# A change to a kernel

A Trainium2 kernel in Tile for eight cores. Each change is traced through the code before it is run; then its result is given, and at the end why.

## The inputs

From the reference program:

~~~python
kernel_name = 'mk_cond_seq_d1_seqx_r4_5a38b0'
_drawn_inputs = setup_float32
def setup_float32(seed: int=0):
    np.random.seed(seed)
    _w = jnp.asarray
    def _rec_inputs():
        import jax
        import jax.numpy as jnp
        _rk = jax.random.key(0)
        x = -0.0003929 + 0.9999 * jax.random.normal(jax.random.fold_in(_rk, 1), (16, 256, 256), jnp.float32)
        _lenS = 256 - jax.random.randint(jax.random.fold_in(_rk, 7), (16,), 0, max(1, 256 // 4) + 1, jnp.int32)
        _lenS2 = 256 - jax.random.randint(jax.random.fold_in(_rk, 8), (16,), 0, max(1, 256 // 4) + 1, jnp.int32)
        cond_256 = -0.0209273 + 1.04763 * jax.random.normal(jax.random.fold_in(_rk, 11), (16, 64), jnp.float32)
        return (x, cond_256)
    x, cond_256 = _rec_inputs()
    def _L0_cond_setup():
        import jax, jax.numpy as jnp
        import numpy as np
        EPS = 1e-06
        def act_quant(x):
            scale = 127.0 / jnp.clip(jnp.max(jnp.abs(x), axis=-1, keepdims=True), 1e-05, None)
            return jnp.clip(jnp.round(x * scale), -128.0, 127.0) / scale
        def weight_quant(w):
            scale = 1.0 / jnp.clip(jnp.mean(jnp.abs(w)), 1e-05, None)
            return jnp.clip(jnp.round(w * scale), -1.0, 1.0) / scale
        key = jax.random.key(0)
        k0, k1, k2, k3, k4 = jax.random.split(key, 5)
        B, S, D, FF, C = (4, 1024, 256, 1024, 64)
        return {'x': jax.random.normal(k0, (B, S, D), jnp.float32), 'cond': jax.random.normal(k1, (B, C), jnp.float32), 'norm_w': jax.random.normal(k2, (D, C), jnp.float32) * 0.02, 'up_w': jax.random.normal(k3, (2 * FF, D), jnp.float32) * 0.02, 'down_w': jax.random.normal(k4, (D, FF), jnp.float32) * 0.02}
    _L0_cond_all = _L0_cond_setup()
    _L0_cond_in = {k: v for k, v in _L0_cond_all.items() if k in ('norm_w', 'up_w', 'down_w')}
    del _L0_cond_all
    return {'x': x, 'cond_256': cond_256, 'L0_cond_norm_w': _L0_cond_in['norm_w'], 'L0_cond_up_w': _L0_cond_in['up_w'], 'L0_cond_down_w': _L0_cond_in['down_w']}
def setup_float32(seed=0):
    import zlib
    import numpy as np
    out = dict(_drawn_inputs(seed))
    spreads = {}
    factors = {'cond_256': 8.0, 'L0_cond_norm_w': 8.0}
    for name, (base, spread) in spreads.items():
        noise = np.random.default_rng([zlib.crc32(name.encode()), seed]).standard_normal(out[name].shape)
        drawn = base * np.exp(spread * noise) if base else spread * noise
        out[name] = jnp.asarray(drawn.astype(out[name].dtype))
    for name, factor in factors.items():
        out[name] = (out[name] * factor).astype(out[name].dtype)
    return out
def setup_inputs():
    return {k: jnp.asarray(v).astype(jnp.bfloat16) for k, v in setup_float32(0).items()}
~~~

## The kernel

This version passes the check below.

~~~python
import contextlib
import concourse.bass as bass
import concourse.tile as tile
from concourse import mybir
from concourse.libnrt import PhysicalAddress, logical_to_physical_core_id
from concourse.masks import make_identity
from concourse.replica_groups import get_dma_mask_from_physical
BF16 = mybir.dt.bfloat16
FP16 = mybir.dt.float16
FP32 = mybir.dt.float32
ACT = mybir.ActivationFunctionType
ALU = mybir.AluOpType
AX = mybir.AxisListType
CORES = 8
NT = 4
OFF = 1536.0
def input_shard_spec():
    eight = ("core_a", "core_b", "hbm")
    return {"x": (eight, None, None), "cond_256": (eight, None)}
def kernel(tc, ins, outs):
    nc = tc.nc
    E = mybir.EngineType
    x, cond = ins["x"], ins["cond_256"]
    norm_w, up_w, down_w = ins["L0_cond_norm_w"], ins["L0_cond_up_w"], ins["L0_cond_down_w"]
    out_v = outs[0][:, :, :].rearrange("(r b) (p k) d -> b k p r d", r=CORES, p=128)
    with (
        tc.sbuf_pool(name="const", bufs=1) as cp,
        tc.sbuf_pool(name="work", bufs=3) as wp,
        tc.psum_pool(name="pt", bufs=2) as pt,
        tc.psum_pool(name="pu", bufs=4) as pu,
        tc.psum_pool(name="py", bufs=2) as py,
        contextlib.ExitStack() as stack,
    ):
        def const(name, shape, dt=FP32):
            return cp.tile([128] + shape, dt, name=name)
        groups = [((0, 4), (4, 8))] * (NT - 1) + [((0, 4), (4, 6), (6, 8))]
        slot = {(j, g): i for i, (j, g) in enumerate((j, g) for j in range(NT) for g in groups[j])}
        recv = {
            (j, (lo, hi)): const(f"recv{j}{lo}", [hi - lo, 256], BF16) for j, (lo, hi) in slot
        }
        shared = {key: r[:, key[1][0] == 0 :, :] for key, r in recv.items()}
        out_sb = [recv[j, (0, 4)][:, 0, :] for j in range(NT)]
        x_sb = const("x_sb", [2, 2, 256], BF16)
        nw_sb = const("nw_sb", [2, 64], BF16)
        cd_sb = const("cd_sb", [2, 64], BF16)
        upT = {f0: const(f"upT{f0}", [2, 512], BF16) for f0 in (0, 4, 8, 12)}
        dnT = const("dnT", [8, 256], BF16)
        zero = const("zero", [512], BF16)
        id_b = const("id_b", [128], BF16)
        ones = const("ones", [128])
        nhalf = const("nhalf", [1])
        half = const("half", [1])
        noff = const("noff", [1])
        warm = const("warm", [1])
        prod = const("prod", [64])
        sc = {(dt, b): const(f"sc{dt}{b}", [1]) for dt in range(2) for b in range(2)}
        hT = {(dt, b): const(f"hT{dt}{b}", [2, 128], BF16) for dt in range(2) for b in range(2)}
        ssq = [const(f"ssq{j}", [1]) for j in range(NT)]
        junk = const("junk", [256], BF16)
        junk2 = const("junk2", [4, 256], BF16)
        ms = [const(f"ms{j}", [1]) for j in range(NT)]
        rstd = [const(f"rstd{j}", [2]) for j in range(2)]
        fl2 = [const(f"fl2{j}", [1]) for j in range(NT)]
        am = {(j, ch): const(f"am{j}{ch}", [1]) for j in range(NT) for ch in range(2)}
        fl = [const(f"fl{j}", [1]) for j in range(NT)]
        asum = [const(f"asum{h}", [1]) for h in range(2)]
        mean = const("mean", [1])
        wsc = const("wsc", [1])
        ta = [const(f"ta{h}", [4, 256], FP16) for h in range(2)]
        wqT = [const(f"wqT{h}", [4, 256], FP16) for h in range(2)]
        neg = const("neg", [128], FP16)
        s4 = [const(f"s4{h}", [2, 256], FP16) for h in range(2)]
        s01 = const("s01", [256], FP16)
        s1 = [const(f"s1{h}", [256], FP16) for h in range(2)]
        hq = [const(f"hq{j}", [1024], BF16) for j in range(NT)]
        dg = [const(f"dg{j}", [128], BF16) for j in range(NT)]
        sb = [const(f"sb{j}", [1], BF16) for j in range(NT)]
        bm = [const(f"bm{j}", [1]) for j in range(NT)]
        rb = [const(f"rb{j}", [1]) for j in range(NT)]
        isb = [const(f"isb{j}", [1]) for j in range(NT)]
        u = [const(f"u{j}", [1]) for j in range(2)]
        rr = [const(f"rr{j}", [1], BF16) for j in range(2)]
        dx = [const(f"dx{j}", [128], BF16) for j in range(2)]
        inv = [const(f"inv{j}", [1]) for j in range(NT)]
        qT = [[const(f"qT{j}{h}", [4, 128], FP16) for h in range(2)] for j in range(NT)]
        psx, pvg, gg, psy = {}, {}, {}, {}
        def load_up(f0):
            nc.sync.dma_start_transpose(upT[f0][:], up_w[f0 * 128 : f0 * 128 + 512, :])
        def load_dn():
            nc.sync.dma_start_transpose(dnT[:], down_w[:, :])
        def warm_mm(n):
            pw = py.tile([128, 512], FP32, name="pw", tag="y")
            for _ in range(n):
                nc.tensor.matmul(pw[:], zero[:, 0:128], zero[:], start=True, stop=True)
        def square(j):
            nc.scalar.activation(
                junk[:], x_sb[:, j // 2, j % 2, :], ACT.Square, accum_out=ssq[j][:]
            )
        def up_half(j, ch, which):
            ps = pu.tile([128, 512], FP32, name="p" + which, tag="u")
            pvg[j, ch, which] = ps
            f0 = 4 * ch + (8 if which == "g" else 0)
            for dt in range(2):
                nc.tensor.matmul(
                    ps[:], hT[dt, j // 2][:, j % 2, :], upT[f0][:, dt, :],
                    start=dt == 0, stop=dt == 1,
                )
        def up_mm(j, ch):
            up_half(j, ch, "g")
            up_half(j, ch, "v")
        def gelu(j, ch):
            g = wp.tile([128, 512], FP32, name="g")
            gg[j, ch] = g
            nc.scalar.activation(g[:], pvg[j, ch, "g"][:], ACT.Gelu, scale=rstd[j // 2][:, j % 2 : j % 2 + 1])
        def mult(j, ch):
            nc.vector.tensor_tensor(
                hq[j][:, ch * 512 : (ch + 1) * 512], pvg[j, ch, "v"][:], gg[j, ch][:], ALU.mult
            )
        def absmax(j, ch):
            nc.vector.tensor_reduce(
                am[j, ch][:], hq[j][:, ch * 512 : (ch + 1) * 512],
                AX.X, ALU.max, apply_absolute_value=True,
            )
        def small(j):
            s_max(j)
            s_rcp(j)
            s_diag(j)
        def s_max(j):
            nc.vector.scalar_tensor_tensor(
                bm[j][:], am[j, 0][:], am[j, 1][:], fl[j][:], ALU.max, ALU.max
            )
        def s_rcp(j):
            nc.vector.reciprocal(rb[j][:], bm[j][:])
        def s_diag(j):
            nc.vector.tensor_scalar(dg[j][:], id_b[:], rb[j][:], 127.0, ALU.mult, ALU.mult)
        def s_b(j):
            nc.vector.tensor_scalar_mul(sb[j][:], rb[j][:], 127.0)
        def s_isb(j):
            nc.vector.reciprocal(isb[j][:], sb[j][:])
        def s_inv(j):
            nc.vector.scalar_tensor_tensor(
                inv[j][:], isb[j][:], mean[:], rstd[j // 2][:, j % 2 : j % 2 + 1],
                ALU.mult, ALU.mult,
            )
        def quant_mm(j, h):
            pool, tag = (pt, "t") if j < 2 else (pu, "u")
            pq = pool.tile([128, 4, 128], FP32, name="pq", tag=tag)
            for k in range(4):
                f = h * 4 + k
                nc.tensor.matmul(
                    pq[:, k, :], hq[j][:, f * 128 : (f + 1) * 128], dg[j][:],
                    start=True, stop=True,
                )
            return pq
        def round_a(j, h, pq):
            nc.scalar.activation(qT[j][h][:], pq[:], ACT.Copy, bias=OFF)
        def unoff_p(j, h):
            nc.gpsimd.tensor_scalar(qT[j][h][:], qT[j][h][:], 1.0, -OFF, ALU.mult, ALU.add)
        def round_v(j, h, pq):
            nc.vector.tensor_scalar_add(qT[j][h][:], pq[:], OFF)
        def quant(j):
            for h in range(2):
                round_a(j, h, quant_mm(j, h))
        started = set()
        def y_mm(j, lhsT, rhs, stop):
            if j not in started:
                psy[j] = py.tile([128, 256], FP32, name="ps_y", tag="y")
            nc.tensor.matmul(psy[j][:], lhsT, rhs, start=j not in started, stop=stop)
            started.add(j)
        def y_half(j, h, stop=False, ks=range(4)):
            for k in ks:
                y_mm(j, qT[j][h][:, k, :], wqT[h][:, k, :], stop and k == 3)
        def y_corr(j, term, stop=False):
            y_mm(j, neg[:], term[:], stop)
        def fin(j):
            nc.vector.scalar_tensor_tensor(
                out_sb[j][:], psy[j][:], inv[j][:], x_sb[:, j // 2, j % 2, :], ALU.mult, ALU.add
            )
        def mk_u(j):
            nc.vector.tensor_scalar(u[j][:], fl[j][:], wsc[:], 1e5, ALU.mult, ALU.mult)
        def s_r(j):
            nc.vector.tensor_tensor(rr[j][:], sb[j][:], u[j][:], ALU.mult)
        def s_rinv(j):
            nc.vector.reciprocal(inv[j][:], rr[j][:])
        def mk_dx(j):
            nc.gpsimd.tensor_tensor(
                dx[j][:], id_b[:], rr[j][:].broadcast_to([128, 128]), ALU.mult
            )
        def y_x(j, stop=False):
            y_mm(j, dx[j][:], x_sb[:, j // 2, j % 2, :], stop)
        def fin_a(j):
            nc.scalar.activation(out_sb[j][:], psy[j][:], ACT.Copy, scale=inv[j][:])
        def mk_rstd(j):
            nc.vector.tensor_scalar(ms[j][:], ssq[j][:], 1.0 / 256.0, 1e-6, ALU.mult, ALU.add)
            nc.gpsimd.tensor_tensor(rstd[j // 2][:, j % 2 : j % 2 + 1], ms[j][:], nhalf[:], ALU.pow)
        def mk_floor(j):
            nc.gpsimd.tensor_scalar(fl2[j][:], ms[j][:], 1e-10, 1.0, ALU.mult, ALU.mult)
            nc.gpsimd.tensor_tensor(fl[j][:], fl2[j][:], half[:], ALU.pow)
        def scale_col(dt, b):
            nc.vector.tensor_tensor_reduce(
                prod[:], nw_sb[:, dt, :], cd_sb[:, b, :], 1.0, 1.0, ALU.mult, ALU.add,
                sc[dt, b][:],
            )
        def scale_x(dt, b):
            nc.vector.tensor_scalar_mul(hT[dt, b][:], psx[b][:, dt], sc[dt, b][:])
        def trans_x(b):
            ps = pt.tile([128, 2, 2, 128], BF16, name="psx", tag="t")
            psx[b] = ps
            for dt in range(2):
                for k in range(2):
                    nc.tensor.transpose(
                        ps[:, dt, k, :], x_sb[:, b, k, dt * 128 : (dt + 1) * 128], id_b[:]
                    )
        def abs_dn(h):
            nc.scalar.activation(
                junk2[:], dnT[:, 4 * h : 4 * h + 4, :], ACT.Abs, accum_out=asum[h][:]
            )
        def ternary_a(h, eng):
            eng.tensor_scalar(
                ta[h][:], dnT[:, h * 4 : h * 4 + 4, :], wsc[:], OFF, ALU.mult, ALU.add
            )
        def ternary_b(h):
            nc.scalar.activation(wqT[h][:], ta[h][:], ACT.Sign, bias=noff[:])
        def wsum_half(h):
            nc.gpsimd.tensor_tensor(s4[h][:], wqT[h][:, 0:2, :], wqT[h][:, 2:4, :], ALU.add)
        def wsum(h):
            nc.gpsimd.tensor_tensor(s1[h][:], s4[h][:, 0, :], s4[h][:, 1, :], ALU.add)
        def wsum_all():
            nc.gpsimd.tensor_tensor(s01[:], s1[0][:], s1[1][:], ALU.add)
        def gather(j):
            for arm in tc.SwitchCoreId([E.Pool, E.SP], n=128):
                base = arm.logical - arm.logical % 8
                rank = arm.logical % 8
                phys = [
                    logical_to_physical_core_id(base + r, arm.node_id_4, trn_type="TRN2")
                    for r in range(8)
                ]
                masks = [get_dma_mask_from_physical(p, phys[0]) for p in phys]
                if rank == 0:
                    if j == 0:
                        cc.wait_entry_barrier(synchronizes=list(shared.values()))
                    b, k = j // 2, j % 2
                    for lo, hi in groups[j]:
                        recvd = recv[j, (lo, hi)]
                        inc = sum(m.bit_count() for m in masks[max(lo, 1) : hi])
                        cc.wait_inc(cc.sems[slot[j, (lo, hi)]], inc, acquire=[shared[j, (lo, hi)]])
                        nc.sync.dma_start(
                            out=out_v[b, k, :, lo:hi, :], in_=recvd[:]
                        )
                else:
                    pa = PhysicalAddress.from_phys(phys[0], node_id=arm.node_id_4)
                    to = next(g for g in groups[j] if g[0] <= rank < g[1])
                    cc.remote_dma(
                        recv[j, to][:, rank - to[0], :], out_sb[j][:],
                        remote_sem=cc.sems[slot[j, to]], pid=pa.pnc, routing_id=pa.rid,
                        dma_engine_mask=masks[rank], local_sem=cc.sems[len(slot)],
                    )
                    if j == NT - 1:
                        cc.wait_inc(
                            cc.sems[len(slot)], NT * masks[rank].bit_count(),
                            acquire_for_writing=[o[:] for o in out_sb], block_collective=True,
                        )
        with tc.manual_schedule(engines={E.PE, E.Activation, E.DVE, E.SP, E.Pool}):
            nc.sync.dma_start(
                out=x_sb[:], in_=x[:, :, :].rearrange("b (p k) d -> p b k d", p=128)
            )
            nc.scalar.dma_start(out=cd_sb[:], in_=cond[:, :].partition_broadcast(128))
            nc.gpsimd.dma_start(out=nw_sb[:], in_=norm_w[:, :].rearrange("(t p) c -> p t c", p=128))
            load_up(8)
            load_up(0)
            load_dn()
            load_up(12)
            load_up(4)
            nc.vector.memzero(zero[:])
            nc.vector.memset(warm[:], 0.0)
            nc.scalar.activation(warm[:], warm[:], ACT.Gelu)
            make_identity(nc, id_b[:])
            nc.vector.memset(nhalf[:], -0.5)
            nc.vector.memset(half[:], 0.5)
            nc.vector.memset(noff[:], -OFF)
            nc.vector.memset(ones[:], 1.0)
            nc.vector.memset(neg[:], -OFF)
            warm_mm(5)
            trans_x(0)
            trans_x(1)
            warm_mm(1)
            square(0)
            scale_col(0, 0)
            mk_rstd(0)
            scale_col(1, 0)
            scale_x(0, 0)
            scale_x(1, 0)
            square(1)
            mk_rstd(1)
            scale_col(0, 1)
            scale_col(1, 1)
            scale_x(0, 1)
            scale_x(1, 1)
            square(2)
            mk_rstd(2)
            square(3)
            mk_rstd(3)
            for j in range(4):
                mk_floor(j)
            up_mm(0, 0)
            gelu(0, 0)
            up_mm(1, 0)
            gelu(1, 0)
            mult(0, 0)
            up_mm(2, 0)
            gelu(2, 0)
            absmax(0, 0)
            mult(1, 0)
            up_mm(3, 0)
            abs_dn(0)
            mult(2, 0)
            absmax(1, 0)
            gelu(3, 0)
            absmax(2, 0)
            abs_dn(1)
            mult(3, 0)
            up_mm(0, 1)
            gelu(0, 1)
            absmax(3, 0)
            ps_m = py.tile([128, 1], FP32, name="ps_m", tag="y")
            for h in range(2):
                nc.tensor.matmul(ps_m[:], ones[:], asum[h][:], start=h == 0, stop=h == 1)
            nc.vector.tensor_scalar(mean[:], ps_m[:], 1.0 / 262144.0, 1e-5, ALU.mult, ALU.max)
            nc.vector.reciprocal(wsc[:], mean[:])
            mult(0, 1)
            up_mm(1, 1)
            gelu(1, 1)
            ternary_a(0, nc.gpsimd)
            ternary_a(1, nc.gpsimd)
            cc = stack.enter_context(
                tc.collective(
                    replica_groups=[list(range(CORES))],
                    shared_outs=list(shared.values()),
                    sems=len(slot) + 1,
                )
            )
            absmax(0, 1)
            ternary_b(0)
            wsum_half(0)
            wsum(0)
            up_mm(2, 1)
            gelu(2, 1)
            mk_u(0)
            s_max(0)
            mk_u(1)
            s_rcp(0)
            s_diag(0)
            up_half(3, 1, "g")
            pq = [quant_mm(0, 0), quant_mm(0, 1)]
            mult(1, 1)
            up_half(3, 1, "v")
            round_a(0, 0, pq[0])
            round_a(0, 1, pq[1])
            unoff_p(0, 1)
            ternary_b(1)
            y_half(0, 0)
            absmax(1, 1)
            s_b(0)
            s_max(1)
            s_r(0)
            s_rcp(1)
            s_rinv(0)
            s_diag(1)
            mk_dx(0)
            pq = [quant_mm(1, 0), quant_mm(1, 1)]
            wsum_half(1)
            mult(2, 1)
            round_a(1, 0, pq[0])
            absmax(2, 1)
            gelu(3, 1)
            y_corr(0, s1[0])
            y_half(0, 1)
            y_x(0, True)
            fin_a(0)
            round_a(1, 1, pq[1])
            y_corr(1, s1[0])
            y_half(1, 0)
            s_b(1)
            s_max(2)
            s_r(1)
            s_rcp(2)
            s_rinv(1)
            s_diag(2)
            mk_dx(1)
            wsum(1)
            gather(0)
            wsum_all()
            mult(3, 1)
            pq = [quant_mm(2, 0), quant_mm(2, 1)]
            absmax(3, 1)
            y_half(1, 1)
            y_x(1)
            y_corr(1, s1[1], True)
            round_a(2, 0, pq[0])
            round_a(2, 1, pq[1])
            fin_a(1)
            gather(1)
            s_b(2)
            s_max(3)
            s_isb(2)
            s_rcp(3)
            s_inv(2)
            s_diag(3)
            y_half(2, 0)
            y_half(2, 1, ks=(0, 1))
            pq = [quant_mm(3, 0), quant_mm(3, 1)]
            y_half(2, 1, ks=(2, 3))
            y_corr(2, s01, True)
            round_a(3, 0, pq[0])
            s_b(3)
            round_v(3, 1, pq[1])
            fin(2)
            gather(2)
            s_isb(3)
            s_inv(3)
            y_corr(3, s01)
            y_half(3, 0)
            y_half(3, 1, True)
            fin(3)
            gather(3)
~~~

## The check

Each version is built for the chip and then run in the instruction-level simulator with its race detector on. The run must end, and the outputs must be finite and agree with the reference within bounds. A version can fail by a data race, a semaphore race, a deadlock, NaN or inf, wrong values, a read of memory that it has not written, or a refusal by the build. The simulator fills memory that was never written with NaN and refuses most reads of bytes that still belong to an earlier tile. Tile gives a tile its slot at its first write; tiles of one tag take their slots in the order in which the code first writes them, while other ready work may be reordered; a deadlock over slots is found when the kernel is built. The race detector takes semaphore waits and drains, with what follows from them, as order. Queue order serves between TensorE's matmuls and transposes, except in the row-tile case below; on another engine it does not order a compute instruction's write after an earlier compute instruction's read, whatever the distance. It also counts as data races, when nothing orders them, two engines on one PSUM bank and 32-partition quadrant, reads included; two matmuls from different row tiles of one tiling mode into one bank and quadrant; and two Pool instructions in which different Q7 cores both read or both write the same 16 partitions, the cores being counted from each operand's start partition. A wait on an engine's compute instruction covers its earlier compute instructions. Most reads of SBUF or PSUM bytes last written under another tensor's name are refused, padding included.

## Change 1, to the kernel above

~~~diff
--- before.py
+++ after.py
@@ -49,7 +49,6 @@
         id_b = const("id_b", [128], BF16)
         ones = const("ones", [128])
         nhalf = const("nhalf", [1])
-        half = const("half", [1])
         noff = const("noff", [1])
         warm = const("warm", [1])
         prod = const("prod", [64])
@@ -60,10 +59,13 @@
         junk2 = const("junk2", [4, 256], BF16)
         ms = [const(f"ms{j}", [1]) for j in range(NT)]
         rstd = [const(f"rstd{j}", [2]) for j in range(2)]
-        fl2 = [const(f"fl2{j}", [1]) for j in range(NT)]
         am = {(j, ch): const(f"am{j}{ch}", [1]) for j in range(NT) for ch in range(2)}
         fl = [const(f"fl{j}", [1]) for j in range(NT)]
-        asum = [const(f"asum{h}", [1]) for h in range(2)]
+        vs = const("vs", [512])
+        asum = const("asum", [1])
+        asum2 = const("asum2", [1])
+        absw = const("absw", [4, 256], BF16)
+        ones_b = const("ones_b", [1], BF16)
         mean = const("mean", [1])
         wsc = const("wsc", [1])
         ta = [const(f"ta{h}", [4, 256], FP16) for h in range(2)]
@@ -97,7 +99,8 @@
                 junk[:], x_sb[:, j // 2, j % 2, :], ACT.Square, accum_out=ssq[j][:]
             )
         def up_half(j, ch, which):
-            ps = pu.tile([128, 512], FP32, name="p" + which, tag="u")
+            pool, tag = (pt, "t") if (j, ch) == (2, 0) else (pu, "u")
+            ps = pool.tile([128, 512], FP32, name="p" + which, tag=tag)
             pvg[j, ch, which] = ps
             f0 = 4 * ch + (8 if which == "g" else 0)
             for dt in range(2):
@@ -115,6 +118,12 @@
         def mult(j, ch):
             nc.vector.tensor_tensor(
                 hq[j][:, ch * 512 : (ch + 1) * 512], pvg[j, ch, "v"][:], gg[j, ch][:], ALU.mult
+            )
+        def copy_v(j, ch):
+            nc.scalar.activation(vs[:], pvg[j, ch, "v"][:], ACT.Copy)
+        def mult_p(j, ch):
+            nc.gpsimd.tensor_tensor(
+                hq[j][:, ch * 512 : (ch + 1) * 512], vs[:], gg[j, ch][:], ALU.mult
             )
         def absmax(j, ch):
             nc.vector.tensor_reduce(
@@ -194,8 +203,9 @@
             nc.vector.tensor_scalar(ms[j][:], ssq[j][:], 1.0 / 256.0, 1e-6, ALU.mult, ALU.add)
             nc.gpsimd.tensor_tensor(rstd[j // 2][:, j % 2 : j % 2 + 1], ms[j][:], nhalf[:], ALU.pow)
         def mk_floor(j):
-            nc.gpsimd.tensor_scalar(fl2[j][:], ms[j][:], 1e-10, 1.0, ALU.mult, ALU.mult)
-            nc.gpsimd.tensor_tensor(fl[j][:], fl2[j][:], half[:], ALU.pow)
+            nc.gpsimd.tensor_scalar(
+                fl[j][:], ms[j][:], rstd[j // 2][:, j % 2 : j % 2 + 1], 1e-5, ALU.mult, ALU.mult
+            )
         def scale_col(dt, b):
             nc.vector.tensor_tensor_reduce(
                 prod[:], nw_sb[:, dt, :], cd_sb[:, b, :], 1.0, 1.0, ALU.mult, ALU.add,
@@ -211,10 +221,30 @@
                     nc.tensor.transpose(
                         ps[:, dt, k, :], x_sb[:, b, k, dt * 128 : (dt + 1) * 128], id_b[:]
                     )
-        def abs_dn(h):
-            nc.scalar.activation(
-                junk2[:], dnT[:, 4 * h : 4 * h + 4, :], ACT.Abs, accum_out=asum[h][:]
-            )
+        def abs_act():
+            nc.scalar.activation(junk2[:], dnT[:, 0:4, :], ACT.Abs, accum_out=asum[:])
+        def abs_pool():
+            nc.gpsimd.tensor_scalar(
+                absw[:].bitcast(mybir.dt.uint32), dnT[:, 4:8, :].bitcast(mybir.dt.uint32),
+                0x7FFF7FFF, None, ALU.bitwise_and,
+            )
+        def abs_pe():
+            ps = py.tile([128, 1], FP32, name="ps_a", tag="y")
+            for i in range(8):
+                nc.tensor.matmul(
+                    ps[:], absw[:, i // 2, i % 2 * 128 : i % 2 * 128 + 128], ones_b[:],
+                    start=i == 0, stop=i == 7,
+                )
+            return ps
+        def mean_abs(ps):
+            nc.vector.tensor_tensor(asum2[:], ps[:], asum[:], ALU.add)
+            ps_m = py.tile([128, 1], FP32, name="ps_m", tag="y")
+            nc.tensor.matmul(ps_m[:], ones[:], asum2[:], start=True, stop=True)
+            return ps_m
+        def mk_mean(ps_m):
+            nc.vector.tensor_scalar(mean[:], ps_m[:], 1.0 / 262144.0, 1e-5, ALU.mult, ALU.max)
+        def mk_wsc():
+            nc.vector.reciprocal(wsc[:], mean[:])
         def ternary_a(h, eng):
             eng.tensor_scalar(
                 ta[h][:], dnT[:, h * 4 : h * 4 + 4, :], wsc[:], OFF, ALU.mult, ALU.add
@@ -276,7 +306,7 @@
             nc.scalar.activation(warm[:], warm[:], ACT.Gelu)
             make_identity(nc, id_b[:])
             nc.vector.memset(nhalf[:], -0.5)
-            nc.vector.memset(half[:], 0.5)
+            nc.vector.memset(ones_b[:], 1.0)
             nc.vector.memset(noff[:], -OFF)
             nc.vector.memset(ones[:], 1.0)
             nc.vector.memset(neg[:], -OFF)
@@ -300,8 +330,6 @@
             mk_rstd(2)
             square(3)
             mk_rstd(3)
-            for j in range(4):
-                mk_floor(j)
             up_mm(0, 0)
             gelu(0, 0)
             up_mm(1, 0)
@@ -312,25 +340,36 @@
             absmax(0, 0)
             mult(1, 0)
             up_mm(3, 0)
-            abs_dn(0)
+            mk_floor(0)
+            mk_floor(1)
+            abs_pool()
+            mk_floor(2)
+            mk_floor(3)
+            abs_act()
             mult(2, 0)
             absmax(1, 0)
+            ps_a = abs_pe()
+            up_half(0, 1, "g")
             gelu(3, 0)
+            gelu(0, 1)
+            ps_m = mean_abs(ps_a)
+            up_half(0, 1, "v")
             absmax(2, 0)
-            abs_dn(1)
-            mult(3, 0)
-            up_mm(0, 1)
-            gelu(0, 1)
-            absmax(3, 0)
-            ps_m = py.tile([128, 1], FP32, name="ps_m", tag="y")
-            for h in range(2):
-                nc.tensor.matmul(ps_m[:], ones[:], asum[h][:], start=h == 0, stop=h == 1)
-            nc.vector.tensor_scalar(mean[:], ps_m[:], 1.0 / 262144.0, 1e-5, ALU.mult, ALU.max)
-            nc.vector.reciprocal(wsc[:], mean[:])
+            mk_mean(ps_m)
+            mk_wsc()
+            copy_v(3, 0)
+            ternary_a(0, nc.gpsimd)
+            mult_p(3, 0)
             mult(0, 1)
             up_mm(1, 1)
             gelu(1, 1)
-            ternary_a(0, nc.gpsimd)
+            absmax(0, 1)
+            mk_u(0)
+            s_max(0)
+            mk_u(1)
+            s_rcp(0)
+            s_diag(0)
+            ternary_b(0)
             ternary_a(1, nc.gpsimd)
             cc = stack.enter_context(
                 tc.collective(
@@ -339,27 +378,20 @@
                     sems=len(slot) + 1,
                 )
             )
-            absmax(0, 1)
-            ternary_b(0)
+            up_mm(2, 1)
+            gelu(2, 1)
+            mult(1, 1)
+            pq = [quant_mm(0, 0), quant_mm(0, 1)]
+            absmax(3, 0)
+            absmax(1, 1)
+            up_mm(3, 1)
+            round_a(0, 0, pq[0])
+            round_a(0, 1, pq[1])
             wsum_half(0)
             wsum(0)
-            up_mm(2, 1)
-            gelu(2, 1)
-            mk_u(0)
-            s_max(0)
-            mk_u(1)
-            s_rcp(0)
-            s_diag(0)
-            up_half(3, 1, "g")
-            pq = [quant_mm(0, 0), quant_mm(0, 1)]
-            mult(1, 1)
-            up_half(3, 1, "v")
-            round_a(0, 0, pq[0])
-            round_a(0, 1, pq[1])
             unoff_p(0, 1)
             ternary_b(1)
             y_half(0, 0)
-            absmax(1, 1)
             s_b(0)
             s_max(1)
             s_r(0)
~~~

### Trace

1. The diff in order.
 - Constants: `half` and `fl2` go; `asum` becomes one [128,1] tile; `vs` [512] fp32, `asum2`, `absw` [4,256] bf16 and `ones_b` are new.
 - `up_half`: item (2, 0) moves from pool `pu` tag "u" to `pt` tag "t".
 - `copy_v` and `mult_p` are new: ACT copies PSUM to `vs`, Pool multiplies.
 - `mk_floor` becomes one Pool `tensor_scalar` with pointer `rstd`.
 - `abs_dn` becomes `abs_act`, `abs_pool`, `abs_pe`, `mean_abs`, `mk_mean` and `mk_wsc`; `ps_a` and `ps_m` use tag "y".
 - Schedule: `memset(half)` becomes `memset(ones_b)`; the floors, mean, `absmax`, `mult(3, 0)`, `quant_mm(0, *)` and `up_mm(3, 1)` move.

2. Floor. The old value is sqrt(ms·1e-10) and the new one is `ms * rstd * 1e-5`. With `rstd` = ms^-0.5 this is 1e-5·sqrt(ms), the same up to rounding. `mk_rstd(0..3)` writes all four `rstd` columns before the first `mk_floor(0)`. Writer and reader are both Pool on the same partitions; Tile tracks the dependency. No use of `half` or `fl2` remains. `mk_u(0)` and `s_max(0)` come later than all floors.

3. Mean arithmetic. Each partition of `dnT` holds 8·256 values. `abs_act` sums blocks 0:4 into `asum[p]`. `abs_pe` runs i=0: `absw[:, 0, 0:128]`, start; i=3: `absw[:, 1, 128:256]`; i=7: `absw[:, 3, 128:256]`, stop. All eight 128-column pieces are covered once. Output m is the sum over partitions and i of column m. `asum2 = ps + asum` mixes column sums with partition sums, but the ones matmul then adds all 128 entries, so the total is right. 128·2048 = 262144 matches the divisor.

4. Operands of that chain. The N=1 matmul has bf16 on both sides and an fp32 PSUM output. `ones_b` is memset before use. `mean_abs` has one PSUM and one SBUF tensor input, which is within the Trainium skill's PSUM rule of at most one PSUM tensor input on VectorE. `ones` and `asum2` are both fp32.

5. `abs_pool`: `dnT[:, 4:8, :].bitcast(uint32)` starts at byte 2048 of the row, a multiple of 4, and 1024 bf16 become 512 words. The mask 0x7FFF7FFF clears bits 15 and 31, the two bf16 signs. Could the immediate be rounded to fp32? That would give 0x7FFF8000 and a bad low half. The Trainium skill's DVE scalar page says that in raw-bit mode an immediate is a raw 32-bit pattern, but it says so for VectorE. For a bitwise operation on Pool the Trainium skill does not say whether it is accepted or how its immediate is carried. GpSimd does handle 32-bit integers natively in its exact add. This place stays open as a risk; no printed line shows a failure.

6. Tag "t", two slots. First writes: psx0, psx1, pg(2,0), pv(2,0), pq(0,0), pq(0,1), pq(1,0), pq(1,1).
 - pg and pv(2,0) need `scale_x` on psx0 and psx1, which the code places before `up_mm(0, 0)`.
 - pq(0,0) and pq(0,1) need `gelu(2, 0)` and `mult(2, 0)`, both earlier.
 - pq(1,*) need `round_a(0, *)`, earlier.
 A [512] fp32 tile is 2048 bytes, one bank, and the pools still take 2+4+2 = 8 banks.

7. Tag "u", four slots. Order: 00g, 00v, 10g, 10v, 30g, 30v, 01g, 01v, 11g, 11v, 21g, 21v, 31g, 31v, then pq(2,*) and pq(3,*).
 - 30g/30v replace 00g/00v: `gelu(0, 0)` and `mult(0, 0)` precede.
 - 01g/01v replace 10g/10v: `gelu(1, 0)` and `mult(1, 0)` precede.
 - 11g/11v replace 30g/30v: `gelu(3, 0)` and `copy_v(3, 0)` precede `up_mm(1, 1)`.
 - 21g/21v replace 01g/01v: `gelu(0, 1)` and `mult(0, 1)` precede.
 - 31g/31v replace 11g/11v: `gelu(1, 1)` and `mult(1, 1)` precede the new place of `up_mm(3, 1)`.
 - pq(2,*) wait on `gelu(2, 1)` and `mult(2, 1)`, pq(3,*) on `gelu(3, 1)` and `mult(3, 1)`, all earlier in code.
 Every wait points backward in the written order, so no slot cycle forms.

8. Tag "y": pw, pw, ps_a, ps_m, y0, y1, y2, y3. `ps_a` needs the first warm tile, which has no reader. y0 replaces `ps_a`, read in `mean_abs`; y1 replaces `ps_m`, read in `mk_mean`. Both come before `y_half(0, 0)`. y2 and y3 wait on `fin_a(0)` and `fin_a(1)`, unchanged.

9. Tag "g" with three bufs: 00, 10, 20, 30, 01, 11, 21, 31. 30 needs `mult(0, 0)`; 01 needs `mult(1, 0)`; 11 needs `mult(2, 0)`; 21 and 31 can use the slots freed by `mult_p(3, 0)`, written before `gelu(2, 1)`, and by `mult(0, 1)`. All are earlier.

10. Cross-engine order. Could Pool's `ternary_a(0)`, ahead of `mult_p(3, 0)`, block itself? It waits on `wsc`, which DVE makes after `ps_m`; that needs `abs_pool`, which stands before it on Pool. PE's `ps_m` matmul waits on DVE's `asum2`, behind `mult(2, 0)` and `absmax(1, 0)`, whose inputs are earlier. `gelu(0, 1)` follows `up_half(0, 1, "g")`. DVE's `absmax(3, 0)` waits on `mult_p`, which needs only `copy_v` and `gelu(3, 0)`. No cycle arises.

11. `mult_p` reads `vs` and `gg`, both SBUF, so the rule that GpSimd cannot touch PSUM is kept. `vs` has one writer and one reader. The halves of `hq[3]` have different writers: Pool for 0:512, DVE for 512:1024. `absmax(3, 0)` follows the Pool write, and `quant_mm(3, *)` follows both.

12. Reads after moves: `s_max(0)` reads `am[0, 0]` and `am[0, 1]`, and `absmax(0, 1)` stands before it. `absmax(1, 1)` now precedes `s_max(1)`. `dg[0]` is made before `quant_mm(0, 0)`. `wsum_half(0)` follows `ternary_b(0)`, and `unoff_p(0, 1)` follows `round_a(0, 1)`. No am, hq or qT is read before its write. `mult(1, 1)` occurs once: its old place is in the removed block.

13. Banks and races: each new PSUM tile fills its own bank, and readers on ACT or DVE wait for the matmul through Tile. Collective semaphores and `gather` are untouched, and `cc` is still entered before its first use in `gather(0)`. Space grows by about 4 KiB, which is small.

14. Weighing: slots, order and arithmetic close. The riskiest new access is the Pool `bitwise_and` on the uint32 view. Its bytes are covered by `absw[:].bitcast(...)` and alignment holds, but its legality on Pool rests on no stated rule; a refusal by the build is the main alternative, and wrong values through a rounded mask come next. The forecast is a pass with that reservation.

Verdict before the run: it passes the check (chance of passing: 60 in 100).

### Result

The version was refused by the build.

~~~text
AssertionError: tensor_scalar on nc.gpsimd: op0=bitwise_and and op1=bypass must each be one of bypass, add, subtract, mult, max, min, is_equal, is_gt, is_ge, is_le, is_lt, the Pool engine's TENSOR_SCALAR op set (neuron-cc: NCC_IXCG966 "Instruction engine check failed (Pool)"; a bit-vector op pair is a Vector-engine-only form there, NCC_IBIR766). not_equal and the bit-vector ops run on nc.vector.tensor_scalar; divide, pow, mod and abs_max on neither engine's tensor_scalar
~~~

## Trying a fix

Steps 5 and 14 named it: `abs_pool` puts `bitwise_and` on `nc.gpsimd`, and the message's Pool set has no bit-vector op. The repair needs absolute sums from listed ops: 2·max(x, 0) − x = |x|, so Pool does `mult` and `max`, and PE subtracts x. Pool keeps its share.

~~~diff
--- before.py
+++ after.py
@@ -67,4 +67,5 @@
         absw = const("absw", [4, 256], BF16)
         ones_b = const("ones_b", [1], BF16)
+        mones_b = const("mones_b", [1], BF16)
         mean = const("mean", [1])
         wsc = const("wsc", [1])
@@ -226,6 +227,5 @@
         def abs_pool():
             nc.gpsimd.tensor_scalar(
-                absw[:].bitcast(mybir.dt.uint32), dnT[:, 4:8, :].bitcast(mybir.dt.uint32),
-                0x7FFF7FFF, None, ALU.bitwise_and,
+                absw[:], dnT[:, 4:8, :], 2.0, 0.0, ALU.mult, ALU.max
             )
         def abs_pe():
@@ -234,5 +234,9 @@
                 nc.tensor.matmul(
                     ps[:], absw[:, i // 2, i % 2 * 128 : i % 2 * 128 + 128], ones_b[:],
-                    start=i == 0, stop=i == 7,
+                    start=i == 0, stop=False,
+                )
+                nc.tensor.matmul(
+                    ps[:], dnT[:, 4 + i // 2, i % 2 * 128 : i % 2 * 128 + 128], mones_b[:],
+                    start=False, stop=i == 7,
                 )
             return ps
@@ -308,4 +312,5 @@
             nc.vector.memset(nhalf[:], -0.5)
             nc.vector.memset(ones_b[:], 1.0)
+            nc.vector.memset(mones_b[:], -1.0)
             nc.vector.memset(noff[:], -OFF)
             nc.vector.memset(ones[:], 1.0)
~~~

`mult` and `max` are both in the printed set, and doubling a bf16 value is exact. The sixteen matmuls form one accumulation group in one `ps_a` tile, with one start and one stop, so slots and banks stay as traced. The new column is two bytes per partition. The sum changes only in fp32 rounding. What remains is a fault that the refusal hid, in the moved schedule or the other Pool operations; a pass is likely. Chance of passing: 83 in 100.

The patched version passed the check.

The run confirms that the patched version builds and agrees with the reference within bounds; it was not run on a chip. The patch cures the fault: the Pool call now does different, accepted arithmetic, and no ordering is added. It gives up the single-pass absolute value, since `absw` now holds twice the positive part and PE runs eight more matmuls. None of the four hunks was tested alone. The printed code shows no other bit-vector call to mend.

## Why change 1 failed

What decides is that an engine's `tensor_scalar` takes only the operators of that engine's own set, and the view's dtype does not widen it. The rule comes from the message, which sends bit-vector operations to VectorE. Before the change no Pool call took an absolute value: `abs_dn` did it on ScalarE with `ACT.Abs`.

On a chip. The build refuses this version, so no program exists and nothing reaches a chip.

The trace in hindsight. Step 5 reached the right line and left it open, and step 14 named a build refusal as the main alternative to its forecast of a pass. The DVE scalar page describes `IS_BITVEC` for the Vector engine alone, and the other `nc.gpsimd.tensor_scalar` calls use only `ALU.mult` and `ALU.add`. That pointed to doubt but gave no refusal; the operator list used here comes from the message.

Step 5's leaning on GpSimd's exact integer add was weak support: that add is a `TENSOR_TENSOR` instruction, while `abs_pool` issues a `tensor_scalar` with a bitwise operator. Its worry over an fp32-rounded mask was not what the build reported, and the patched version has no mask.

Steps 6 to 9 count the banks and slots; the patched version keeps those tiles and passes. Step 1 lists `mult(3, 0)` among the calls that move; the diff removes that call, and `copy_v(3, 0)` with `mult_p(3, 0)` take its place, as steps 7 and 9 to 11 assume.

To carry over. When a change puts a `tensor_scalar` on `nc.gpsimd`, check each of its two operators against Pool's set of bypass, add, subtract, mult, max, min and the five comparisons that the message lists; a bitwise operator belongs on `nc.vector`, or its result can be built from operators in the set.
